# A change to a kernel

A Trainium2 kernel in raw Bass. Each change is traced through the code before it is run; then its result is given, and at the end why.

## The inputs

The reference program's inputs, by name, type and shape:

~~~text
x: float32 [8, 256, 256]
ctx_1024: float32 [8, 77, 256]
mask_Bx1xSxS2_ff1: float32 [8, 1, 256, 77]
g_xattn: float32 [1]
g_ffn: float32 [1]
L0_xattn_wq_w: float32 [256, 256]
L0_xattn_wq_b: float32 [256]
L0_xattn_wk_w: float32 [256, 256]
L0_xattn_wk_b: float32 [256]
L0_xattn_wv_w: float32 [256, 256]
L0_xattn_wv_b: float32 [256]
L0_xattn_wo_w: float32 [256, 256]
L0_xattn_wo_b: float32 [256]
L0_ffn_router_w: float32 [256, 4]
L0_ffn_router_b: float32 [4]
L0_ffn_w1: float32 [4, 256, 1024]
L0_ffn_w3: float32 [4, 256, 1024]
L0_ffn_w2: float32 [4, 1024, 256]
~~~

## The kernel

This version passes the check below. Parts that the changes do not touch are left out, as marked.

~~~python
from contextlib import ExitStack
import numpy as np
import concourse.bass as bass
from concourse import mybir
from concourse.alu_op_type import AluOpType as ALU
ACT = mybir.ActivationFunctionType
F32 = mybir.dt.float32
F32R = mybir.dt.float32r
BF16 = mybir.dt.bfloat16
I32 = mybir.dt.int32
U32 = mybir.dt.uint32
AX = mybir.AxisListType
P = 128
B, SQ, D = 8, 256, 256
SK = 77
H, DH = 16, 16
# ... lines 17 to 20 left out
DC = D // P
HG = H // DC
HR = HG // 2
RT = HR * DH
GK = HG * SK
BK = 4 * SK
NC = -(-GK // P)
ROWS = [min(P, GK - c * P) for c in range(NC)]
HEAD0 = [c * P // SK for c in range(NC)]
VH = DH + 1
WIDTH = [((c * P + ROWS[c] - 1) // SK - HEAD0[c] + 1) * VH for c in range(NC)]
VC = max(WIDTH)
# ... lines 33 to 53 left out
RW = 64
# ... lines 55 to 63 left out
NB = 4
AHEAD = 3
def constants():
    row = np.arange(NC * P)
    ident = np.eye(P, dtype=np.float32)
    head_rows = (np.arange(P)[:, None] // DH % HR == np.arange(HR)[None]).astype(np.float32)
    owner = np.zeros((P, NC, VC), np.float32)
    for c in range(NC):
        rows, cols = c * P + np.arange(ROWS[c])[:, None], HEAD0[c] * VH + np.arange(WIDTH[c])[None]
        owner[:ROWS[c], c, :WIDTH[c]] = rows // SK == cols // VH
    spread = (row[None] % SK == np.arange(SK)[:, None]).astype(np.float32)
    tie = (np.arange(E)[None, :] < np.arange(E)[:, None]).astype(np.float32).ravel()
    until = (np.arange(E)[None, :] <= np.arange(E)[:, None]).astype(np.float32).ravel()
    earlier = (np.arange(P)[:, None] < np.arange(P)[None, :]).astype(np.float32)
    slot = np.arange(SLOTS)
    two = np.arange(2 * E)
# ... lines 80 to 83 left out
    select = np.concatenate([head_rows, owner.reshape(P, NC * VC), np.pad(spread, ((0, P - SK), (0, 0)))], 1)
# ... lines 85 to 88 left out
    return {"small": small, "select": select, "tokens": tokens, "pad": pad.view(np.float32)}
def flamingo_block(nc, x, ctx_t, mask, rows, columns, wq, wk, wv, wo, rw, w1, w3, w2, small_in, select_in, tokens_in, pad_in, out, grouped):
    with ExitStack() as keep:
# ... lines 92 to 117 left out
        shared = sb("shared", [P, B * H * VH])
        ctxT = sb("ctxT", [P, DC, B * SK])
        tokens = sb("tokens", [P, NT, 4], I32)
        earlier = sb("earlier", [P, P], BF16)
        ones = sb("ones", [P, P], BF16)
        stats2 = sb("stats2", [P, GN, 6])
        mv2 = sb("mv2", [P, GN, 2])
        vareps2 = sb("vareps2", [P, GN])
        rstd2 = sb("rstd2", [P, GN])
        mean_off2 = sb("mean_off2", [P, GN])
        logits = sb("logits", [P, GN, E])
        above = sb("above", [P, GN, E, E])
        equal = sb("equal", [P, GN, E, E])
        above2 = sb("above2", [P, GN, E, 2])
        order = sb("order", [P, GN, E])
        pick = sb("pick", [P, GN, TOP, E])
        chosen_b = sb("chosen_b", [P, GN, E], BF16)
        each = sb("each", [P, GN, TOP, E])
        each_2 = sb("each_2", [P, GN, TOP, 2])
        own_logit = sb("own_logit", [P, GN, TOP])
        behind = sb("behind", [P, GN])
        total = sb("total", [P, GN])
        share = sb("share", [P, GN, TOP])
        places_base = sb("places_base", [P, (GN + 1) * E])
        place, base = places_base[:, 0:GN * E].rearrange("p (t e) -> p t e", t=GN), places_base[:, GN * E:]
        one_row = sb("one_row", [P, P])
        put_f = sb("put_f", [P, GN, TOP])
        place_at = sb("place_at", [P, 2, GN, TOP], U32)
        count, tiles, fresh, last_slot, first_slot, ahead, begin_step, used, given, left = (sb(n, [P, E]) for n in (
            "count", "tiles", "fresh", "last_slot", "first_slot", "ahead", "begin_step", "used", "given", "left"))
        stand = sb("stand", [P, 3, E])
        taken = stand[:, 0]
        count_two = sb("count_two", [P, 2, E])
        begun_two = sb("begun_two", [P, 2 * E, STEPS])
        fresh_two, last_two, first_two, ahead_two, begin_two, used_two = (sb(n, [P, 2 * E]) for n in (
            "fresh_two", "last_two", "first_two", "ahead_two", "begin_two", "used_two"))
        until_fresh = sb("until_fresh", [P, 2 * E, 2 * E])
        step_two = sb("step_two", [P, 2 * E - 1])
        past_two, owner_two, stepped_two = (sb(n, [P, REST, 2 * E - 1]) for n in ("past_two", "owner_two", "stepped_two"))
        begun = sb("begun", [P, E, STEPS])
        fresh_until = sb("fresh_until", [P, E, E])
        begin = sb("begin", [P, E + 1])
        past = sb("past", [P, SLOTS, E])
        stepped = sb("stepped", [P, SLOTS, E])
        owner_no = sb("owner_no", [P, SLOTS])
        start_no = sb("start_no", [P, SLOTS])
        rows_out = shared[:, 0:2 * GN * ROW].rearrange("p (a t n) -> p a t n", a=2, t=GN)
        xn2T = ctxT[:].rearrange("p c n -> p (c n)")[:, 0:DC * GN * P].rearrange("p (j n) -> p j n", n=P)
# ... lines 166 to 171 stand in the diff
        column_in = sb("column_in", [P, 2, DC])
        bqs, bks = column_in[:, 0], column_in[:, 1]
        blank = sb("blank", [P, P])
        stats1 = sb("stats1", [P, NT, 6])
        mv1 = sb("mv1", [P, NT, 2])
        vareps1 = sb("vareps1", [P, NT])
        rstd1 = sb("rstd1", [P, NT])
        mean_off = sb("mean_off", [P, NT])
        lowest = sb("lowest", [P, NS, HG])
        rden = sb("rden", [P, HG])
        ctxn = sb("ctxn", [P, QT, H, DH])
        ctxnT = sb("ctxnT", [P, DC, SQ])
        meta = sb("meta", [P, 2, TH, ROW - D])
        att = ExitStack()
        kT = sb("kT", [P, DC, B * SK], stack=att)
        wqs = sb("wqs", [P, DC, D], stack=att)
        xn = sb("xn", [P, QT, D], stack=att)
        xnT = sb("xnT", [P, DC, SQ], stack=att)
# ... lines 190 to 196 stand in the diff
        score = sb("score", [P, NS, HG, SK], stack=att)
        prob = sb("prob", [P, 2, HG * SK], stack=att)
        probT = sb("probT", [P, 2, NC, P], stack=att)
        vblock = sb("vblock", [P, NC, B, DC, VC], stack=att)
        att.close()
        w_hi = sb("w_hi", [P, NB, 2 * DC, P], F32R)
        w_lo = sb("w_lo", [P, NB, 2 * DC, P], F32R)
        xt_hi = sb("xt_hi", [P, 2, DC, TILE], F32R)
        xt_lo = sb("xt_lo", [P, 2, DC, TILE], F32R)
        act_g = sb("act_g", [P, 2, TILE])
        w2_hi = sb("w2_hi", [P, 2, 2, D], F32R)
        w2_lo = sb("w2_lo", [P, 2, 2, D], F32R)
        hid_hi = sb("hid_hi", [P, NB, TILE], F32R)
        hid_lo = sb("hid_lo", [P, NB, TILE], F32R)
        y_out = sb("y_out", [P, 2, TH, D])
        inner = sb("inner", [P, NB, P])
        ps_scores = [keep.enter_context(nc.psum_tensor(f"ps_scores{i}", [P, 2, 512], F32)) for i in range(2)]
        ps_probT, ps_wide, ps_misc = (keep.enter_context(nc.psum_tensor(n, [P, 512], F32)) for n in ("ps_probT", "ps_wide", "ps_misc"))
        ps_av = ps_wide[:, 0:DC * HG * VH].rearrange("p (g h n) -> p g h n", g=DC, h=HG)
        ps_vals = [(ps_probT, ps_route), (ps_scores[1][:, 0], ps_scores[1][:, 1])]
        def halves(bank):
            return bank.rearrange("p (m n) -> p m n", m=2)
        ps_gu = [halves(bank) for bank in (ps_scores[0][:, 0], ps_scores[0][:, 1], ps_scores[1][:, 0], ps_probT[:])]
        ps_x = halves(ps_scores[1][:, 1])
        ps_y = [halves(bank) for bank in (ps_wide[:], ps_misc[:])]
        ld_x = [sem(f"ld_x{i}") for i in range(len(X_PARTS))]
        ld_small, ld_select, ld_rows, ld_columns, ld_mask = sem("ld_small"), sem("ld_select"), sem("ld_rows"), sem("ld_columns"), sem("ld_mask")
        ld_ctx = [sem(f"ld_ctx{i}") for i in range(2)]
        ld_wk, ld_wv, ld_wq, ld_wo, ld_rw = sem("ld_wk"), sem("ld_wv"), sem("ld_wq"), sem("ld_wo"), sem("ld_rw")
        ld_tokens, ld_w13, ld_w2 = sem("ld_tokens"), sem("ld_w13"), sem("ld_w2")
        padded, out_begun = sem("padded"), sem("out_begun")
        cleared = sem("cleared")
        mean_off_done = sem("mean_off_done")
        mask_ready = sem("mask_ready")
        keys_done, keys_copied = sem("keys_done"), sem("keys_copied")
        vals_done, vals_copied = sem("vals_done"), sem("vals_copied")
        bo_ready = sem("bo_ready")
        tanh_done = sem("tanh_done")
        stat_step, aggr_step, stat_done, rstd_done, norm_done = sem("stat_step"), sem("aggr_step"), sem("stat_done"), sem("rstd_done"), sem("norm_done")
        xT_done, xT_copied = sem("xT_done"), sem("xT_copied")
        q_done, q_copied = sem("q_done"), sem("q_copied")
        kblock_done = sem("kblock_done")
        vspread_done, vblock_done = sem("vspread_done"), sem("vblock_done")
# ... lines 240 to 285 left out
        def norm2(act, k, some):
# ... lines 287 to 289 left out
            for i in some:
                act.activation(rows_out[:, k % 2, i, 0:D], token_tile(GN * k + i), ACT.Identity,
                               bias=mean_off2[:, i:i + 1], scale=rstd2[:, i:i + 1]).then_inc(norm2_done, 1)
        def turn2(pe, k, j, bank=ps_route):
# ... lines 294 to 298 left out
            for o, (i, c) in enumerate(PIECES[j]):
                mm = pe.transpose(bank[:, o * P:(o + 1) * P], rows_out[:, k % 2, i, c * P:(c + 1) * P], ident)
            mm.then_inc(x2T_done, 1)
# ... lines 302 to 307 left out
        def route_product(pe, k, bank=ps_route, tiles=range(GN)):
            pe.wait_ge(x2T_copied, len(PIECES) * (k + 1))
            for i in tiles:
                for c in range(DC):
                    mm = pe.matmul(bank[:, i * RW:(i + 1) * RW], xn2T[:, DC * i + c], rws[:, c, :],
                                   start=(c == 0), stop=(c == DC - 1))
            if tiles[-1] == GN - 1:
                mm.then_inc(lg_done, 1)
# ... lines 316 to 379 left out
        def rank(pe, k):
# ... lines 381 to 393 left out
            for j in range(GN):
                mm = pe.matmul(ps_route[:, GN * E:(GN + 1) * E], ones[:], picks[:, j * E:(j + 1) * E],
                               start=False, stop=(j == GN - 1), skip_group_check=True)
            mm.then_inc(rank_done, 1)
# ... lines 398 to 415 left out
        def scatter(pool, k, some):
# ... lines 417 to 420 left out
            for i, j in some:
# ... lines 422 to 579 left out
            if isinstance(s, int) and s in TAKEN:
                eng.wait_ge(handed, HANDED[TAKEN.index(s)])
            at = slot_expert[0:1, s:s + 1] if isinstance(s, int) else slot_expert[0:1, bass.ds(s, 1)]
            return eng.value_load(at, min_val=0, max_val=E - 1)
        def short_unit(s, f):
            return FC * (s - FULLS) + f
        def run_slots(slot, short):
            for s in range(UNROLLED):
                slot(s, s % 2)
            with slot.engine.Fori(0, PAIRS) as j:
                for i in range(2):
                    slot(2 * j + UNROLLED + i, (UNROLLED + i) % 2)
            slot(FULLS - 1, (FULLS - 1) % 2)
            for s in range(FULLS, SLOTS):
                short(s, s % 2)
        def tiles_of(s):
            return 1 if isinstance(s, int) and s >= FULLS else TH
        def tiles_before(s):
            return TH * s if not isinstance(s, int) or s <= FULLS else TH * FULLS + s - FULLS
        def added_by(s):
            return 16 * sum(tiles_of(i) for i in range(s % 2, s, 2))
        def unit_weights(e, f):
            return w13[:, bass.ds(e, 1), :, f * P:(f + 1) * P].rearrange("p o c n -> p (o c) n")
        def pair_w2(e, q):
            return w2s[:, bass.ds(e, 1), 2 * q:2 * q + 2, :].rearrange("p o f n -> p (o f) n")
        def is_slot(s, n):
            return isinstance(s, int) and s == n
        with nc.Block() as block:
            @block.sync
            def _(sp):
                def matrix(w):
                    return w.rearrange("(c p) n -> p c n", p=P)
                def load_x(i):
                    b0, b1 = X_PARTS[i]
                    sp.dma_start(xall[:, b0 * QT:b1 * QT, :], x[b0:b1].rearrange("b (t p) d -> p (b t) d", p=P)).then_inc(ld_x[i], 16)
                sp.dma_start(wks[:], matrix(wk)).then_inc(ld_wk, 16)
                for h in range(2):
                    mine = slice(h * BK, (h + 1) * BK)
                    sp.dma_start(ctxT[:, :, mine], matrix(ctx_t)[:, :, mine]).then_inc(ld_ctx[h], 16)
                load_x(0)
                sp.dma_start(wvs[:], matrix(wv)).then_inc(ld_wv, 16)
                load_x(1)
                sp.dma_start(wqs[:], matrix(wq)).then_inc(ld_wq, 16)
# ... lines 623 to 629 stand in the diff
                    for m, w in enumerate((w1, w3)):
                        sp.dma_start(w13[:, e, m * DC:(m + 1) * DC, :], matrix(w[e])).then_inc(ld_w13, 16)
                    sp.dma_start(w2s[:, e], matrix(w2[e])).then_inc(ld_w2, 16)
                sp.dma_start(grouped.rearrange("(k r) n -> k r n", r=TILE), pad_in.unsqueeze(0).to_broadcast([GROUPED_ROWS // TILE, TILE, ROW])).then_inc(padded, 16)
                sp.dma_start(out[T:T + TILE, :], pad_in[:, 0:D]).then_inc(out_begun, 16)
                for b in range(B):
                    if b == B - 1:
                        sp.wait_ge(vals_done, 2)
                        sp.wait_ge(handed, HAND)
                        for k in range(GB):
                            sp.wait_ge(scattered[k], 16 * TOP * GN)
                        for s in range(2):
                            r = sp.value_load(slot_start[0:1, s:s + 1], min_val=0, max_val=GROUPED_ROWS - TILE)
                            sp.dma_start(xg[:, s], grouped[bass.ds(r, TILE), 0:D].rearrange("(t p) n -> p t n", p=P)).then_inc(x_in[s], 16)
                    sp.wait_ge(x2_done, b + 1)
                    sp.dma_start(out[b * SQ:(b + 1) * SQ, :].rearrange("(t p) d -> p t d", p=P), xall[:, b * QT:(b + 1) * QT, :]).then_inc(out_begun, 16)
                def load_x(s):
                    sp.wait_ge(x_turned, s - 1)
                    if s in TAKEN:
                        i = TAKEN.index(s)
                        sp.wait_ge(handed, HANDED[i])
                        if i <= EARLY:
                            sp.wait_ge(scattered[(i + 1) % 2], 16 * TOP * GN * ((i + 1) // 2 + 1))
                    n = tiles_of(s)
                    r = sp.value_load(slot_start[0:1, s:s + 1], min_val=0, max_val=GROUPED_ROWS - TILE)
                    sp.dma_start(xg[:, s % 2, 0:n], grouped[bass.ds(r, n * P), 0:D].rearrange("(t p) n -> p t n", p=P)).then_inc(x_in[s % 2], 16)
                def load_meta(s):
                    if s > 1:
                        sp.wait_ge(added[s % 2], added_by(s))
                    n = tiles_of(s)
                    r = sp.value_load(slot_start[0:1, s:s + 1], min_val=0, max_val=GROUPED_ROWS - TILE)
                    sp.dma_start(meta[:, s % 2, 0:n], grouped[bass.ds(r, n * P), D:ROW].rearrange("(t p) n -> p t n", p=P)).then_inc(meta_in[s % 2], 16)
                load_meta(0)
                for s in range(2, SLOTS):
                    load_x(s)
                    load_meta(s - 1)
                load_meta(SLOTS - 1)
            @block.scalar
            def _(act):
                act.dma_start(small[:], small_in).then_inc(ld_small, 16)
                with nc.allow_non_contiguous_dma(reason="biases laid along the partitions"):
                    act.dma_start(column_in[:].rearrange("p m c -> p (m c)"), columns.rearrange("(m p) -> p m", p=P)).then_inc(ld_columns, 16)
                act.wait_ge(ld_ctx[1], 16)
                act.dma_start(row_in[:], rows.unsqueeze(0).to_broadcast([P, rows.shape[0]])).then_inc(ld_rows, 16)
                act.dma_start(select[:], select_in).then_inc(ld_select, 16)
# ... lines 675 to 684 left out
                for g in range(DC):
                    act.wait_ge(keys_done, g + 1)
                    act.activation(kT[:, g, :].rearrange("p (h n) -> p h n", h=2), ps_scores[g][:, :, 0:4 * SK],
                                   ACT.Identity, bias=bks[:, g:g + 1]).then_inc(keys_copied, 1)
# ... lines 689 to 809 left out
                    for f in range(FC):
                        u, v = FC * s + f, short_unit(s, f)
                        if v > 1:
                            act.wait_ge(inner_turned, v - 1)
                        silu(u, f, P)
                        if f:
                            inner_copy(s, f - 1)
                        elif s > FULLS:
                            inner_copy(s - 1, FC - 1)
                        if f < FC - AHEAD:
                            weights_hi(u + AHEAD, e, f + AHEAD)
                        elif not last:
                            if f == FC - AHEAD:
                                e_after = expert_of(act, s + 1)
                            weights_hi(u + AHEAD, e_after, f + AHEAD - FC)
                        if f == 5 and not last:
                            x_hi(s + 1, 1 - a)
                    if last:
                        inner_copy(s, FC - 1)
                def routing(u):
                    k = NG - 1
                    if u in (18, 19, 20, 21):
                        norm2(act, k, (u - 18,))
                    if u in (22, 24, 26):
                        turned2_copy(act, k, (u - 22) // 2)
                    if u in (5, 37):
                        ranks_copy(act, NG - 2 if u == 5 else k)
                slot.engine = act
                act.wait_ge(ld_w13, 16 * 2 * E)
                act.wait_ge(ld_w2, 16 * E)
                act.wait_ge(kblock_done, 2 * B)
                act.wait_ge(scores_done, 2 * NS * B)
                act.wait_ge(masked, NS * B)
                e = expert_of(act, 0)
                for f in range(AHEAD - 1):
                    weights_hi(f, e, f)
                ctxT_copy(B - 1)
                x_hi(0, 0)
                weights_hi(AHEAD - 1, e, AHEAD - 1)
                act.activation(column_in[:, 0], half[:, 0:DC], ACT.Silu)
                run_slots(slot, short)
            @block.gpsimd
            def _(pool):
# ... lines 853 to 858 stand in the diff
                    t0, t1 = (QT * b for b in X_PARTS[i])
                    pool.wait_ge(stat_done, i + 1)
                    pool.tensor_tensor(rstd1[:, t0:t1], vareps1[:, t0:t1], half[:, t0:t1], ALU.pow).then_inc(rstd_done, 1)
                def keys(b, g):
                    if after_first(b):
                        pool.wait_ge(scores_done, 2 * (NS * (b - 1) + QT * (g + 1)))
                    pool.tensor_tensor(kblock[:, g], wide(kT[:, g, bass.ds(b * SK, SK)], HR),
                                       head_rows.unsqueeze(2).to_broadcast([P, HR, SK]), ALU.mult).then_inc(kblock_done, 1)
                def bias_add(b):
                    pool.wait_ge(norm_done, 2 * b + 2)
                    pool.tensor_tensor(xall[:, bass.ds(b * QT, QT), :], xall[:, bass.ds(b * QT, QT), :], wide(bos, QT),
                                       ALU.add).then_inc(biased, 1)
                def lower(b, s):
                    pool.wait_ge(lowest_found, NS * b + s + 1)
                    pool.tensor_tensor(score[:, s], score[:, s], lowest[:, s].unsqueeze(2).to_broadcast([P, HG, SK]),
                                       ALU.subtract).then_inc(lowered, 1)
                def body(b, first=False, last=False):
                    lower(b, 0)
                    if b in FINAL:
                        gates(pool, FINAL[b])
                        fill(pool, FINAL[b])
                        places(pool, FINAL[b])
                    elif not last:
                        keys(b + 1, 0)
                    lower(b, 1)
                    if b in BEGIN:
                        deviation2(pool, BEGIN[b])
                    if b in FINAL:
                        if not last:
                            keys(b + 1, 0)
                        scatter(pool, FINAL[b], COPIES[0:2])
                    lower(b, 2)
                    if b == 1:
                        rsqrt(2)
                    if not last:
                        bias_add(b + 1)
                    if b in FINAL:
                        scatter(pool, FINAL[b], COPIES[2:4])
                    lower(b, 3)
                    if not last:
                        keys(b + 1, 1)
                    if b in FINAL:
                        scatter(pool, FINAL[b], COPIES[4:8])
                pool.wait_ge(cleared, 1)
# ... lines 903 to 905 left out
                pool.wait_ge(keys_copied, 1)
                keys(0, 0)
                pool.wait_ge(ld_mask, 16)
                pool.tensor_scalar(maskt[:], maskt[:], -UNIT / np.sqrt(DH), 0.0, ALU.mult, ALU.add).then_inc(mask_ready, 1)
                pool.wait_ge(keys_copied, 2)
# ... lines 911 to 970 left out
            def _(dve):
# ... lines 972 to 993 left out
                def mask_scores(b, s, first):
                    n = NS * b + s
                    dve.wait_ge(scores_done, 2 * (n + 1))
                    if not first:
                        dve.wait_ge(exp_done, n + 1 - NS)
                    mask_tile = maskt[:, bass.ds(b * QT + s % QT, 1), :].unsqueeze(2).to_broadcast([P, 2, HG // 2, SK])
                    dve.tensor_tensor(score[:, s].rearrange("p (a h) k -> p a h k", a=2),
                                      ps_scores[s % 2][:, :, 0:BK].rearrange("p a (h k) -> p a h k", k=SK),
                                      mask_tile, ALU.mult).then_inc(masked, 1)
                def sink_zeros(b, s):
                    dve.wait_ge(masked, NS * b + s + 1)
                    dve.scalar_tensor_tensor(out=score[:, s], in0=score[:, s], scalar=0.0, in1=score[:, s],
                                             op0=ALU.is_equal, op1=ALU.add).then_inc(soft_step, 1)
                def find_lowest(b, s):
                    dve.wait_ge(soft_step, NS * b + s + 1)
                    dve.tensor_reduce(lowest[:, s], score[:, s], AX.X, ALU.min).then_inc(lowest_found, 1)
# ... lines 1010 to 1023 left out
                def finish(b, s, first):
                    divide(b, s, first)
                    context(b, s)
                def values(c, i):
                    dve.wait_ge(vspread_done, 2 * c + i + 1)
                    n = WIDTH[c]
                    half_b = slice(i * B // 2, (i + 1) * B // 2)
                    dve.tensor_tensor(vblock[0:ROWS[c], c, half_b, :, 0:n].rearrange("p b g n -> p (b g) n"),
                                      ps_vals[0][i][0:ROWS[c], 0:B * n].rearrange("p (a n) -> p a n", n=n),
                                      wide(owner[0:ROWS[c], c, 0:n], B), ALU.mult).then_inc(vblock_done, 1)
                def body(b):
                    for s in range(NS):
                        mask_scores(b, s, False)
                        if isinstance(b, int) and b == 1:
                            if s < 2:
                                sums(2, NT - 4 + 2 * s, NT - 2 + 2 * s)
                            elif s == 2:
                                variance_of_x(2)
                            else:
                                off_mean(2)
                        routing = b in BEGIN or b in FINAL
                        if s == 1 and routing:
                            finish(b - 1, 2, False)
                            if b in BEGIN:
                                variance2(dve, BEGIN[b])
                        sink_zeros(b, s)
                        if s == NS - 1:
                            finish(b, 0, False)
                        elif not (s == 1 and routing):
                            finish(b - 1, s + 1, False)
                        find_lowest(b, s)
                        if s == 0 and b > 1:
                            if b in FINAL:
                                invert(dve, FINAL[b])
                            residual(b - 2)
                            batch_stats(dve, b - 2)
                        if s == 2 and b in FOLLOW:
                            logit(dve, FOLLOW[b])
                            compare(dve, FOLLOW[b])
                            order_of(dve, FOLLOW[b])
                        if s == 3 and b in FOLLOW:
                            choose(dve, FOLLOW[b])
                            lag(dve, FOLLOW[b])
                for i in range(2):
# ... lines 1068 to 1091 stand in the diff
                    mask_scores(0, s, True)
                    t0 = NT - 8 + 2 * (s - 2)
                    sums(2, t0, t0 + 2)
                    sink_zeros(0, s)
                    find_lowest(0, s)
                finish(0, 0, True)
                body(1)
                dve.memset(taken, 0.0).then_inc(route_set, 1)
                dve.tensor_copy(base, first_row).then_inc(based, 1)
                for b in range(2, B):
                    body(b)
                hand_out(dve, 0)
                hand_out_begin(dve, 0)
                finish(B - 1, 1, False)
                residual(B - 2)
                hand_out_owner(dve, 0)
                hand_out_rest(dve, 0)
                finish(B - 1, 2, False)
                finish(B - 1, 3, False)
                logit(dve, NG - 2, ps_scores[1][:, 0])
                def w2_lo_of(s, e, q):
                    dve.wait_ge(w2_hi_done, FC // 2 * s + q + 1)
                    dve.tensor_tensor(w2_lo[:, q % 2], pair_w2(e, q), w2_hi[:, q % 2].bitcast(F32), ALU.subtract).then_inc(w2_lo_done, 1)
                def weights_lo(v, e, f):
                    dve.wait_ge(w_hi_done, v + 1)
                    dve.tensor_tensor(w_lo[:, f % NB], unit_weights(e, f), w_hi[:, f % NB].bitcast(F32), ALU.subtract).then_inc(w_lo_done, 1)
                def hidden(u, f, n):
                    dve.wait_ge(silu_done, u + 1)
                    dve.tensor_tensor(ps_gu[f % NB][:, 1, 0:n], act_g[:, f % 2, 0:n], ps_gu[f % NB][:, 1, 0:n], ALU.mult).then_inc(hid_done, 1)
                def hidden_lo(u, f, n):
                    dve.wait_ge(hid_hi_done, u + 1)
                    dve.tensor_tensor(hid_lo[:, f % NB, 0:n], ps_gu[f % NB][:, 1, 0:n], hid_hi[:, f % NB, 0:n].bitcast(F32), ALU.subtract).then_inc(hid_lo_done, 1)
                def x_lo(s, a):
                    dve.wait_ge(x_hi_done, s + 1)
                    n = tiles_of(s) * P
                    dve.tensor_tensor(xt_lo[:, a, :, 0:n], ps_x[:, :, 0:n], xt_hi[:, a, :, 0:n].bitcast(F32), ALU.subtract).then_inc(x_lo_done, 1)
                def scale(s, a, e):
                    dve.wait_ge(down_done, FC * (s + 1))
                    if isinstance(s, int):
                        dve.wait_ge(meta_in[a], 16 * (s // 2 + 1))
                    else:
                        dve.wait_ge(meta_in[a], meta_turn(s, a))
                    if not (isinstance(s, int) and s < 2):
# ... lines 1135 to 1227 left out
                    if u == 49:
                        rest_slots(dve)
                    if u == 52:
                        half_given(dve)
                    if u == 54:
                        half_left(dve)
                    if u == 56:
                        half_begin(dve)
                    if u == 58:
                        half_owner(dve)
                    if u == 60:
                        half_slots(dve)
                slot.engine = dve
                e = expert_of(dve, 0)
                for f in range(AHEAD - 1):
                    weights_lo(f, e, f)
                x_lo(0, 0)
                residual(B - 1)
                weights_lo(AHEAD - 1, e, AHEAD - 1)
                run_slots(slot, short)
                scale(SLOTS - 1, (SLOTS - 1) % 2, expert_of(dve, SLOTS - 1))
            @block.tensor
            def _(pe):
                def turn_x(b):
                    pe.wait_ge(norm_done, 2 * b + 2)
                    if after_first(b):
                        pe.wait_ge(q_copied, 2 * b)
                    if not (isinstance(b, int) and b <= 2):
                        pe.wait_ge(x2_done, b - 2)
                    for c in range(DC):
                        for t in range(QT):
                            mm = pe.transpose(ps_misc[:, c * SQ + t * P:c * SQ + (t + 1) * P], xn[:, t, c * P:(c + 1) * P], ident)
                    mm.then_inc(xT_done, 1)
                def project_q(b):
                    pe.wait_ge(xT_copied, b + 1)
                    for g in range(DC):
                        for c in range(DC):
                            mm = pe.matmul(ps_misc[:, g * SQ:(g + 1) * SQ], wqs[:, c, g * P:(g + 1) * P], xnT[:, c, :],
                                           start=(c == 0), stop=(c == DC - 1))
                    mm.then_inc(q_done, 1)
                def spread_v(c, i):
                    if c:
                        pe.wait_ge(vblock_done, 2 * (c - 1) + i + 1)
# ... lines 1271 to 1277 stand in the diff
                    if s == 0:
                        pe.wait_ge(q_copied, 2 * b + 2)
                    if t == 0:
                        pe.wait_ge(kblock_done, 2 * b + g + 1)
                    if not (first and s < 2):
                        pe.wait_ge(masked, NS * b + s - 1)
                    for i in range(2):
                        mine = slice(i * RT, (i + 1) * RT)
                        pe.matmul(ps_scores[s % 2][:, i, 0:BK], qT[mine, g, t * P:(t + 1) * P],
                                  kblock[mine, g].rearrange("p h k -> p (h k)"), start=True, stop=True).then_inc(scores_done, 1)
                def turn_p(b, s, first):
                    n = NS * b + s
                    pe.wait_ge(exp_done, n + 1)
                    if not (first and s == 0):
                        pe.wait_ge(turned_copied, 2 * n - 1)
                    for c in range(NC - 1):
                        mm = pe.transpose(ps_probT[:, c * P:(c + 1) * P], prob[:, s % 2, c * P:(c + 1) * P], ident)
                    mm.then_inc(turned, 1)
                def turn_p_end(b, s, first):
                    n = NS * b + s
                    if not (first and s == 0):
                        pe.wait_ge(turned_copied, 2 * n)
                    pe.transpose(ps_probT4[0:ROWS[4], :], prob[:, s % 2, 4 * P:4 * P + ROWS[4]], ident).then_inc(turned, 1)
                def attend(b, s, first):
                    n = NS * b + s
                    pe.wait_ge(turned_copied, 2 * (n + 1))
                    if not (first and s == 0):
                        pe.wait_ge(ctx_done, n)
                    for c in range(NC):
                        w = WIDTH[c]
                        mm = pe.matmul(ps_av[:].rearrange("p g h n -> p g (h n)")[:, :, HEAD0[c] * VH:HEAD0[c] * VH + w], probT[0:ROWS[c], s % 2, c, :],
                                       vblock[0:ROWS[c], c, bass.ds(b, 1), :, 0:w].rearrange("p o g n -> p (o g) n"),
                                       start=(c == 0), stop=(c == NC - 1), skip_group_check=True)
                    mm.then_inc(av_done, 1)
                def turn_ctx(b, last):
                    pe.wait_ge(ctx_done, NS * (b + 1))
                    if last:
                        pe.wait_ge(x2_done, b)
                    else:
                        pe.wait_ge(q_copied, 2 * (b + 3))
                    for g in range(DC):
                        for t in range(QT):
                            mm = pe.transpose(ps_misc[:, g * SQ + t * P:g * SQ + (t + 1) * P],
                                              ctxn[:, t, g * HG:(g + 1) * HG, :].rearrange("p h n -> p (h n)"), ident)
                    mm.then_inc(ctxT_done, 1)
                def project_o(b):
                    pe.wait_ge(ctxT_copied, b + 1)
                    for t in range(QT):
                        for g in range(DC):
                            mm = pe.matmul(ps_misc[:, t * D:(t + 1) * D], ctxnT[:, g, t * P:(t + 1) * P], wos[:, g, :],
                                           start=(g == 0), stop=(g == DC - 1))
                    mm.then_inc(wo_done, 1)
                def body(b, first=False, last=False):
# ... lines 1331 to 1344 left out
                    if first:
                        pe.wait_ge(vblock_done, 2 * NC)
# ... lines 1347 to 1357 left out
                    attend(b, 0, first)
                    if b in BEGIN:
                        turn2(pe, BEGIN[b], 0)
                    if not first:
                        turn_ctx(b - 1, last)
                    turn_p(b, 1, first)
                    if b in BEGIN:
                        pe.wait_ge(x2T_copied, len(PIECES) * BEGIN[b] + 1)
                    turn_p_end(b, 1, first)
                    if not last:
                        scores(b + 1, 0, False)
                    attend(b, 1, first)
                    if b in BEGIN:
                        turn2(pe, BEGIN[b], 1)
                    if b in FOLLOW:
                        rank(pe, FOLLOW[b])
                    if not first:
                        project_o(b - 1)
                    turn_p(b, 2, first)
                    if b in BEGIN:
                        pe.wait_ge(x2T_copied, len(PIECES) * BEGIN[b] + 2)
                    if b in FOLLOW:
                        pe.wait_ge(ranked, FOLLOW[b] + 1)
                    turn_p_end(b, 2, first)
                    if not last:
                        scores(b + 1, 1, False)
                    if last:
                        pe.wait_ge(masked, NS * B)
                        fill_gap(pe, FILL["weights"], ps_scores[0][:, 1])
                    attend(b, 2, first)
                    if b in BEGIN and not last:
                        turn2(pe, BEGIN[b], 2)
                pe.wait_ge(cleared, 2)
                for i in range(WARM):
                    pe.matmul(ps_misc[:, 0:P], blank[:], blank[:], start=True, stop=True)
                pe.wait_ge(ld_wk, 16)
                for g in range(DC):
                    for h in range(2):
                        if g == 0:
                            pe.wait_ge(ld_ctx[h], 16)
                        for c in range(DC):
                            mm = pe.matmul(ps_scores[g][:, h, 0:4 * SK], wks[:, c, g * P:(g + 1) * P], ctxT[:, c, h * 4 * SK:(h + 1) * 4 * SK],
                                           start=(c == 0), stop=(c == DC - 1))
# ... lines 1401 to 1419 stand in the diff
                spread_v(0, 1)
                scores(0, 1, True)
                for c in range(1, NC):
                    for i in range(2):
                        spread_v(c, i)
                body(0, first=True)
                body(1)
                for b in range(2, B - 1):
                    body(b)
                body(B - 1, last=True)
                turn2(pe, NG - 2, 2, ps_scores[0][:, 0])
                turn_p(B - 1, 3, False)
                turn_p_end(B - 1, 3, False)
                route_product(pe, NG - 2, ps_scores[1][:, 0], range(0, 2))
                attend(B - 1, 3, False)
                route_product(pe, NG - 2, ps_scores[1][:, 0], range(2, GN))
                turn_ctx(B - 1, True)
                def turn_in(s, a):
                    pe.wait_ge(x_in[a], 16 * (s // 2 + 1) if isinstance(s, int) else 8 * (s + (2 - a)))
                    if not is_slot(s, 0):
                        pe.wait_ge(x_lo_done, s)
                    for c in range(DC):
                        for t in range(tiles_of(s)):
                            mm = pe.transpose(ps_x[:, c, t * P:(t + 1) * P], xg[:, a, t, c * P:(c + 1) * P], ident)
                    mm.then_inc(x_turned, 1)
                def up(u, f, a, n):
                    pe.wait_ge(w_lo_done, u + 1)
                    if not (isinstance(u, int) and u < NB):
                        pe.wait_ge(hid_lo_done, u - NB + 1)
                    k = 0
                    for m in range(2):
                        for c in range(DC):
                            wh, wl = (w[:, f % NB, m * DC + c] for w in (w_hi, w_lo))
                            for lhs, rhs in ((wh, xt_hi), (wh, xt_lo), (wl, xt_hi)):
                                mm = pe.matmul(ps_gu[f % NB][:, m, 0:n], lhs, rhs[:, a, c, 0:n], start=(k == 0), stop=(k % (3 * DC) == 3 * DC - 1),
                                               skip_group_check=True)
                                k += 1
                    mm.then_inc(up_done, 1)
                def down(s, f, a):
                    pe.wait_ge(hid_lo_done, FC * s + f + 1)
                    if f % 2 == 0:
                        pe.wait_ge(w2_lo_done, FC // 2 * s + f // 2 + 1)
                    if f == 0 and is_slot(s, 1):
# ... lines 1463 to 1465 left out
                    for t in range(tiles_of(s)):
                        hh, hl = (h[:, f % NB, t * P:(t + 1) * P] for h in (hid_hi, hid_lo))
                        wh, wl = (w[:, f // 2 % 2, f % 2] for w in (w2_hi, w2_lo))
                        for i, (lhs, w) in enumerate(((hh, wh), (hh, wl), (hl, wh))):
                            mm = pe.matmul(ps_y[a][:, t], lhs, w, start=(f == 0 and t == 0 and i == 0),
                                           stop=(f == FC - 1 and i == 2), skip_group_check=True)
                    mm.then_inc(down_done, 1)
# ... lines 1473 to 1485 left out
                def short_up(s, f, a):
# ... lines 1487 to 1492 left out
                    for c in range(DC):
                        xh, xl = (x[:, a, c, 0:P] for x in (xt_hi, xt_lo))
                        wh, wl = (w[:, f % NB, c::DC, :] for w in (w_hi, w_lo))
                        for i, (lhs, rhs) in enumerate(((xh, wh), (xl, wh), (xh, wl))):
                            mm = pe.matmul(ps_gu[f % NB][:, :, 0:P], lhs, rhs, start=(c == 0 and i == 0), stop=(c == DC - 1 and i == 2))
                    mm.then_inc(up_done, 1)
# ... lines 1499 to 1546 left out
def kernel(**inputs):
# ... lines 1548 to 1551 left out
    laid = {"x": inputs["x"],
            "ctx_t": np.asarray(inputs["ctx_1024"]).transpose(2, 0, 1).reshape(D, B * SK),
# ... lines 1554 to 1565 left out
~~~

## The check

Each version is built for the chip and then run in the instruction-level simulator with its race detector on. The run must end, and the outputs must be finite and agree with the reference within bounds. A version can fail by a data race, a semaphore race, a deadlock, NaN or inf, wrong values, a read of memory that it has not written, or a refusal by the build. The simulator fills memory that was never written with NaN and refuses most reads of bytes that still belong to an earlier tile.

## Change 1, to the kernel above

~~~diff
--- before.py
+++ after.py
@@ -166,6 +166,7 @@
         xg = sb("xg", [P, 2, TH, D])
         ps_route = keep.enter_context(nc.psum_tensor("ps_route", [P, 512], F32))
         ps_probT4 = ps_route[:, 384:512]
+        vals_rows = shared[:].rearrange("p (b n) -> p b n", b=B)
         vals = shared[0:SK].rearrange("p (b n) -> p b n", b=B)
         wks, wvs = xg[:, 0], xg[:, 1]
         wos = sb("wos", [P, DC, D])
@@ -190,7 +191,7 @@
         select = sb("select", [P, HR + NC * VC + NC * P], stack=att)
         head_rows = select[:, 0:HR]
         owner = select[:, HR:HR + NC * VC].rearrange("p (c n) -> p c n", c=NC)
-        spread = select[0:SK, HR + NC * VC:]
+        spread = select[:, HR + NC * VC:]
         qT = sb("qT", [P, DC, SQ], stack=att)
         kblock = sb("kblock", [P, DC, HR, SK], stack=att)
         maskt = sb("maskt", [P, NT, SK], stack=att)
@@ -623,7 +624,7 @@
                 sp.dma_start(maskt[:], mask.rearrange("b o (t p) k -> p (b o t) k", p=P)).then_inc(ld_mask, 16)
                 load_x(2)
                 sp.dma_start(wos[:], matrix(wo)).then_inc(ld_wo, 16)
-                sp.wait_ge(cleared, 4)
+                sp.wait_ge(cleared, 5)
                 sp.dma_start(rws[:, :, 0:E], matrix(rw)).then_inc(ld_rw, 16)
                 sp.dma_start(tokens[:], tokens_in).then_inc(ld_tokens, 16)
                 for e in range(E):
@@ -853,6 +854,9 @@
                 pool.memset(half[:], -0.5).then_inc(cleared, 1)
                 pool.memset(euler[:], float(np.e))
                 pool.memset(blank[:], 0.0).then_inc(cleared, 1)
+                pool.wait_ge(cleared, 2)
+                pool.memset(shared[P // 2:], 0.0).then_inc(cleared, 1)
+                pool.wait_ge(cleared, 3)
                 pool.memset(vals.rearrange("p b (h n) -> p b h n", n=VH)[:, :, :, DH:], 1.0).then_inc(cleared, 1)
                 pool.memset(rws[:], 0.0).then_inc(cleared, 1)
                 def rsqrt(i):
@@ -1068,24 +1072,30 @@
                     sums(i, *(QT * b for b in X_PARTS[i]))
                     variance_of_x(i)
                     off_mean(i)
-                dve.wait_ge(cleared, 3)
+                dve.wait_ge(cleared, 4)
                 dve.wait_ge(ld_rows, 16)
                 for i in range(2):
+                    if i:
+                        dve.wait_ge(mask_ready, 1)
+                        mask_scores(0, 0, True)
+                        sink_zeros(0, 0)
+                        find_lowest(0, 0)
                     dve.wait_ge(vals_done, i + 1)
                     for j in range(4):
                         dve.tensor_tensor(vals[:, 4 * i + j, :].rearrange("p (h n) -> p h n", n=VH)[:, :, 0:DH],
                                           ps_vals[i][j // 2][0:SK, (j % 2) * D:(j % 2 + 1) * D].rearrange("p (h n) -> p h n", n=DH),
                                           bvs[0:SK, :].rearrange("p (h n) -> p h n", n=DH), ALU.add).then_inc(vals_copied, 1)
                 dve.wait_ge(ld_select, 16)
-                dve.wait_ge(mask_ready, 1)
-                for s in range(2):
-                    mask_scores(0, s, True)
-                    values(2 * s, 0)
-                    values(2 * s, 1)
-                    sink_zeros(0, s)
-                    values(2 * s + 1, 0)
-                    find_lowest(0, s)
-                    values(2 * s + 1, 1)
+                values(0, 0)
+                values(0, 1)
+                mask_scores(0, 1, True)
+                values(1, 0)
+                sink_zeros(0, 1)
+                values(1, 1)
+                find_lowest(0, 1)
+                for c in (2, 3):
+                    values(c, 0)
+                    values(c, 1)
                 values(NC - 1, 0)
                 values(NC - 1, 1)
                 for s in range(2, NS):
@@ -1271,7 +1281,7 @@
                     n = WIDTH[c]
                     pe.matmul(ps_vals[0][i][0:ROWS[c], 0:B * n].rearrange("p (b g n) -> p b g n", g=DC, n=n),
                               spread[:, c * P:c * P + ROWS[c]],
-                              vals[:, i * B // 2:(i + 1) * B // 2, :].rearrange("p b (g n) -> p b g n", g=DC)[:, :, :, HEAD0[c] * VH:HEAD0[c] * VH + n],
+                              vals_rows[:, i * B // 2:(i + 1) * B // 2, :].rearrange("p b (g n) -> p b g n", g=DC)[:, :, :, HEAD0[c] * VH:HEAD0[c] * VH + n],
                               start=True, stop=True).then_inc(vspread_done, 1)
                 def scores(b, s, first):
                     g, t = s // QT, s % QT
@@ -1401,19 +1411,22 @@
                     mm.then_inc(keys_done, 1)
                 pe.wait_ge(ld_small, 16)
                 turn_x(0)
-                pe.wait_ge(ld_wv, 16)
-                for i in range(2):
-                    if i:
-                        pe.wait_ge(keys_copied, 2)
-                    for j in range(4):
+                def values(i, some):
+                    for j in some:
                         for c in range(DC):
                             mm = pe.matmul(ps_vals[i][j // 2][0:SK, (j % 2) * D:(j % 2 + 1) * D],
                                            ctxT[:, c, (4 * i + j) * SK:(4 * i + j + 1) * SK],
                                            wvs[:, c, :], start=(c == 0), stop=(c == DC - 1))
-                    mm.then_inc(vals_done, 1)
+                    if some[-1] == 3:
+                        mm.then_inc(vals_done, 1)
+                pe.wait_ge(ld_wv, 16)
+                values(0, range(0, 2))
                 pe.wait_ge(ld_wq, 16)
                 project_q(0)
+                values(0, range(2, 4))
                 scores(0, 0, True)
+                pe.wait_ge(keys_copied, 2)
+                values(1, range(0, 4))
                 pe.wait_ge(vals_copied, B)
                 pe.wait_ge(ld_select, 16)
                 spread_v(0, 0)
~~~

### Trace

1. Hunks in order.
   - Line 166: new view `vals_rows`, all 128 partitions of `shared`, beside `vals` (partitions 0 to 76).
   - Line 190: `spread` grows from `select[0:SK, ...]` to all partitions.
   - Line 623: SP waits for `cleared` 5 instead of 4.
   - Line 853: Pool waits for `cleared` 2, zeroes `shared[64:128]` with an increment, and waits for 3 before the ones.
   - Line 1068: DVE waits for `cleared` 4. `mask_scores(0,0)`, `sink_zeros` and `find_lowest` move between the two `vals` halves; the `values(c, i)` calls are reordered around s=1.
   - Line 1271: the spread matmul reads `vals_rows`.
   - Line 1401: PE splits the first value product around `project_q(0)`, moves `scores(0,0)` ahead of the second, and moves the `keys_copied` 2 wait.

2. Counts of `cleared`. The printed increments on Pool are half 1, blank 2, shared zero 3, ones 4, rws 5. DVE waited for the ones before the change, so `dve.wait_ge(cleared, 4)` keeps that point and covers the zeroing too. SP loads into `rws[:, :, 0:E]` after the zero of `rws`, so 5 is right. PE's `cleared` 2 needs `blank`, still the second. Pool's later `cleared` 1 is met. Any further waiter in left-out lines cannot be checked here.

3. Can the zeroing overwrite good data? Partitions 64 to 76 belong to both the zero memset and `vals`. The ones memset follows `pool.wait_ge(cleared, 3)`, which only the zero memset's completion can reach. That matters because the Trainium skill, in its GPSIMD reference, warns that consecutive Pool instructions are no barrier between the Q7 cores. DVE's additions into the same partitions come after `cleared` 4, hence after the zeroing too. The write order holds on both paths.

4. Is every byte of the wider matmul operands written? The contraction now covers 128 partitions. For `vals_rows`, partitions 0 to 76 get 16 columns per head from DVE and the 17th from Pool. Partitions 77 to 127 get zero over all B*H*VH = 8·16·17 = 2176 columns. For `spread`, `np.pad(spread, ((0, P - SK), (0, 0)))` puts zeros in partitions 77 to 127, and `select[:]` is loaded whole. The added products are 0·0, with no NaN. Stationary and moving operands both span partitions 0 to 127. With GK = 616, NC = 5 and ROWS[4] = 104, the last slice is columns 512 to 615 of 640, inside the view.

5. Is the PE read ordered after those writes? PE waits `vals_copied` B = 8. DVE made those increments after `cleared` 4, and Pool reached 4 only after 3. PE also waits `ld_select` 16 before `spread_v(0, 0)`. The other tenant of the bytes is `rows_out`, written by `norm2` on all 128 partitions. Its writers already had to stay clear of the spread's read of partitions 0 to 76 in the same columns. The left-out writers into `rows_out` are not seen; the printed `norm2` use covers whole partitions.

6. PE value split. `values(0, range(0, 2))`: j = 0, 1 fill bank `ps_probT`; `some[-1]` is 1, no increment. `values(0, range(2, 4))`: j = 2, 3 fill `ps_route`, last is 3, `vals_done` becomes 1. `values(1, range(0, 4))` fills both banks of `ps_scores[1]`, `vals_done` 2. The rows written are still 4i+j = 0..7. Each j finishes both its c matmuls before the next start flag in its bank, so no open group is cleared. `project_q(0)` in between writes only `ps_misc`.

7. Does `scores(0,0)` now overwrite keys before they are copied? It writes both banks of `ps_scores[0]`, which held the g = 0 keys. The wait for `keys_copied` 2 no longer precedes it. However, t = 0 brings `pe.wait_ge(kblock_done, 1)`, and Pool runs `keys(0, 0)` only after `pool.wait_ge(keys_copied, 1)`. That increment is the ACT read of `ps_scores[0]`. The g = 1 keys live in `ps_scores[1]`, and `pe.wait_ge(keys_copied, 2)` stands directly before `values(1, ...)`.

8. Bank sharing while both engines run. DVE reads `ps_probT` and `ps_route` after `vals_done` 1, while PE may be in `scores(0,0)` or `values(1)`, which use `ps_scores[0]` and `ps_scores[1]`. DVE then reads `ps_scores[0]` in `mask_scores(0,0)` after `scores_done` 2, while PE writes only `ps_scores[1]`. `spread_v(0, i)` reuses the first pair after `vals_copied` 8. `scores(0,1)` overwrites `ps_scores[1]` after the same 8, when DVE has finished reading the second values. No two engines meet in one bank.

9. Deadlock around the moved DVE calls. At i = 1 DVE waits `mask_ready` 1: Pool gives it after `keys(0,0)` and `ld_mask`, and the mask DMA is issued ahead of SP's `cleared` 5 wait. `scores_done` 2 needs `q_copied` 2, `kblock_done` 1 and the first value product; none needs `vals_copied`. The transposes for q need `norm_done`, whose DVE statistics precede this loop. The ACT lines that copy q are left out, so a `vals_done` 2 wait there cannot be excluded by print. On the printed lines PE then passes `keys_copied` 2 and produces `vals_done` 2 without DVE. DVE completes `vals_copied` 5 to 8, and PE continues.

10. The spread interleaving. PE issues `spread_v(0,0)`, `spread_v(0,1)`, `scores(0,1)`, then c = 1 to 4. DVE does `values(0,0)`, `values(0,1)`, then waits `scores_done` 4, which needs no vblock count. Next `values(1,0)` waits `vspread_done` 3, and PE's `spread_v(1,0)` waits `vblock_done` 1. For c = 3, i = 1 PE waits 6 and DVE waits `vspread_done` 8. The last DVE call gives 10 = 2*NC. Order of (c, i) matches on both sides, so counts keep their meaning.

11. Soft chain. `masked`, `soft_step` and `lowest_found` reach 1 for s = 0, then 2 for s = 1, in the old order. `sink_zeros(0,1)` waits `masked` 2, and `find_lowest(0,1)` waits `soft_step` 2. `values` writes only `vblock`, so it may lie between them. `ld_select` now follows `mask_scores(0,0)`, which reads only `maskt` and PSUM, and still precedes every use of `owner`.

12. New operand rules. The Pool memset starts at partition 64 in SBUF and touches no PSUM. No SBUF tile was added.

13. Weighing. The riskiest new access is the PE read of `shared` partitions 77 to 127; it is closed by the zero memset, the `cleared` 3 and 4 waits, and `pe.wait_ge(vals_copied, B)`. Second is the early `scores(0,0)`, closed by `kblock_done` 1 behind `keys_copied` 1. The remaining doubt is hidden ACT ordering. The forecast is a pass.

Verdict before the run: it passes the check (chance of passing: 90 in 100).

### Result

The version passed the check. It also gave the right result on a Trainium2 chip.

## Why change 1 passed

A near version failed with a data race:

~~~text
RaceCondition: Serialization hazard (Pool instruction with Q7 core 4 writing SBUF partitions 64-79 then Pool instruction with Q7 core 0 writing SBUF partitions 64-79): the earlier instruction is Pool instruction #7 and engine Pool is only synchronized with Pool instructions through #4 when the current instruction issues; two Q7 cores both reading, or both writing, the same 16 SBUF partitions at the same time can corrupt data and hang the Pool engine (seen on trn2 hardware). Make the Pool engine wait for the earlier instruction's completion before it issues the current one.
Earlier instruction:
[cut]
~~~

From that version to this one:

~~~diff
--- before.py
+++ after.py
@@ -855,4 +855,5 @@
                 pool.memset(euler[:], float(np.e))
                 pool.memset(blank[:], 0.0).then_inc(cleared, 1)
+                pool.wait_ge(cleared, 2)
                 pool.memset(shared[P // 2:], 0.0).then_inc(cleared, 1)
                 pool.wait_ge(cleared, 3)
~~~

The easiest place to break is the first Pool memset that does not start at partition 0. `pool.memset(blank[:], 0.0)` starts at 0, so core 4 serves partitions 64-79. `pool.memset(shared[P // 2:], 0.0)` starts at 64, so the count restarts and core 0 serves those partitions. Nothing else makes the cores keep step.

The near version lacked only `pool.wait_ge(cleared, 2)`. Its message names exactly that handover: core 4 writing 64-79, then core 0 writing 64-79, unsynchronized. The text of instruction #7 is cut; from the order of the code it is likely the `blank` memset. The two memsets write different buffers, so the hazard lies in the shared partitions, not in shared bytes. The wait holds Pool until `blank`, the second increment, has completed.

The way back is closed too: `pool.wait_ge(cleared, 3)` stands before the ones memset on `vals`, which starts at 0 again, and it also orders the overlapping bytes. In the kernel before the change these neighbouring memsets all started at partition 0, so each core kept its own partitions.

The deciding rule comes from the message. The GPSIMD page of the Trainium skill warns only that a Pool instruction reading what another core wrote can be stale.

The wider matmul reads initialized rows: zeros in partitions 77 to 127 of both operands, ordered by `vals_copied` and `ld_select`.

The trace in hindsight. The forecast was right. Steps 2 to 4 decided it for the new bytes, and steps 7 to 10 for the moved PE and DVE work. The account is incomplete: step 3 explains `cleared` 3 by the overlap of bytes and never says what `pool.wait_ge(cleared, 2)` is for, and step 12 notes "The Pool memset starts at partition 64" without asking which core then serves 64-79. That was the real risk.

Step 2 (further `cleared` waiters), step 5 (other writers of `rows_out`) and step 9 (ACT's order) rested on left-out lines. The pass closes these for the simulator, and the right result on the chip shows no hang there in that run.

To carry over. When a Pool compute instruction with a new start partition is added, compare the start partitions of its Pool neighbours.
